# A change to a kernel

A Trainium2 kernel in raw Bass. Each change is traced through the code before it is run; then its result is given, and at the end why.

## The inputs

From the reference program:

~~~python
kernel_name = 'mk_decoder_preln_d2_seqx_r8_5553f2'
~~~

The reference program's inputs, by name, type and shape:

~~~text
x: float32 [16, 128, 128]
ctx_768: float32 [16, 128, 96]
L0_attn_w_qkv: float32 [128, 384]
L0_attn_w_out: float32 [128, 128]
L0_attn_b_out: float32 [128]
L0_xattn_Wq: float32 [128, 128]
L0_xattn_bq: float32 [128]
L0_xattn_Wk: float32 [96, 128]
L0_xattn_bk: float32 [128]
L0_xattn_Wv: float32 [96, 128]
L0_xattn_bv: float32 [128]
L0_xattn_Wo: float32 [128, 128]
L0_xattn_bo: float32 [128]
L0_ffn_Wg: float32 [128, 8]
L0_ffn_bg: float32 [8]
L0_ffn_W1: float32 [8, 128, 512]
L0_ffn_b1: float32 [8, 512]
L0_ffn_W2: float32 [8, 512, 128]
L0_ffn_b2: float32 [8, 128]
L1_attn_Wq: float32 [128, 1024]
L1_attn_Wkv: float32 [128, 2048]
L1_attn_Wo: float32 [1024, 128]
L1_xattn_Wv: float32 [64, 128]
L1_xattn_bv: float32 [64]
L1_xattn_Wt: float32 [64, 96]
L1_xattn_bt: float32 [64]
L1_ffn_w_gate: float32 [352, 128]
L1_ffn_w_up: float32 [352, 128]
L1_ffn_w_down: float32 [128, 352]
~~~

## The kernel

This version passes the check below. Parts that the changes do not touch are left out, as marked.

~~~python
from contextlib import ExitStack
import concourse.bass as bass
from concourse import mybir
F32 = mybir.dt.float32
F32R = mybir.dt.float32r
BF16 = mybir.dt.bfloat16
ALU = mybir.AluOpType
ACT = mybir.ActivationFunctionType
AX = mybir.AxisListType
B = 16
S = 128
D = 128
C = 96
E = 8
H = 16
HD = D // H
NG = 4
# ... lines 18 to 21 left out
def wait(eng, sem, t, per=1, plus=0):
    value = per * t + plus
    if isinstance(value, int) and value <= 0:
        return
    eng.wait_ge(sem, value)
# ... lines 27 to 35 left out
def valid(t, count):
    return not isinstance(t, int) or 0 <= t < count
def loop_staged(eng, count, step, ahead=2, behind=1):
# ... lines 39 to 54 left out
def give_back(nc, *stages):
    nc.all_engine_barrier()
    nc.clear_and_free_semaphores([x for s in stages for x in s.values()])
    nc.all_engine_barrier()
def load_block(nc, M, d):
    with ExitStack() as ctx:
        s = semaphores(nc, "load", "x consts cleared stats aggr mv")
        with nc.Block() as block:
            @block.sync
            def _(sp):
                for q in range(4):
                    sp.dma_start(M.x[:, 4 * q:4 * q + 4, :],
                                 d["x"][4 * q:4 * q + 4].rearrange("b p d -> p b d")).then_inc(s["x"], 16)
                sp.wait_ge(s["x"], 64)
            @block.scalar
            def _(act):
                act.dma_start(M.ident[:, :], d["ident"]).then_inc(s["consts"], 16)
                act.dma_start(M.signs[:, :], d["signs"]).then_inc(s["consts"], 16)
                act.wait_ge(s["consts"], 32)
            @block.gpsimd
            def _(pool):
                nc.gpsimd.memset(M.ones[:, :], 1.0).then_inc(s["cleared"], 1)
                nc.gpsimd.memset(M.head_ones[:, :], 0.0).then_inc(s["cleared"], 1)
                for p in range(2):
                    nc.gpsimd.memset(M.kxx[p][:, :, :, :].bitcast(F32), 0.0).then_inc(s["cleared"], 1)
                    nc.gpsimd.memset(M.qxx[p][:, :, :, :].bitcast(F32), 0.0).then_inc(s["cleared"], 1)
                    nc.gpsimd.memset(M.v_exp[p][:, :, :], 0.0).then_inc(s["cleared"], 1)
                pool.wait_ge(s["cleared"], 8)
                nc.gpsimd.memset(diagonal(M.head_ones[:, :].rearrange("p (g c) -> p g c", g=1)), 1.0).then_inc(s["cleared"], 1)
                pool.wait_ge(s["cleared"], 9)
            @block.vector
            def _(dve):
                dve.wait_ge(s["x"], 64)
                with dve.Fori(0, B) as t:
                    wait(dve, s["aggr"], t)
                    nc.vector.bn_stats(M.stats[:, :], M.x[:, t, :]).then_inc(s["stats"], 1)
                    wait(dve, s["stats"], t, plus=1)
                    rest(dve, M)
                    nc.vector.bn_aggr(M.mv1[:, :], M.stats[:, :]).then_inc(s["aggr"], 1)
                    wait(dve, s["aggr"], t, plus=1)
                    nc.vector.tensor_copy(M.mv[:, t, :], M.mv1[:, :]).then_inc(s["mv"], 1)
                dve.wait_ge(s["mv"], B)
def scales_block(nc, M, tag):
    with ExitStack() as ctx:
        s = semaphores(nc, tag, "var root done")
        with nc.Block() as block:
            @block.vector
            def _(dve):
                nc.vector.tensor_scalar(M.rstd[:, :, 0], M.mv[:, :, 1], EPS_LN, None, ALU.add).then_inc(s["var"], 1)
                dve.wait_ge(s["root"], 1)
                nc.vector.reciprocal(M.rstd[:, :, 0], M.root[:, :]).then_inc(s["done"], 1)
                dve.wait_ge(s["done"], 1)
            @block.scalar
            def _(act):
                act.wait_ge(s["var"], 1)
                nc.scalar.activation(M.root[:, :], M.rstd[:, :, 0], ACT.Sqrt).then_inc(s["root"], 1)
def layer0_attention(nc, M, d, tag, cross):
# ... lines 112 to 118 stand in the diff
        wk = sb("wk", [KC, NG, 128])
        wv = sb("wv", [KC, D])
        wo = sb("wo", [D, D])
        bo = sb("bo", [1, D])
        bq = sb("bq", [1, NG, 128])
        xn, xt = sb("xn", [S, D]), sb("xt", [D, S])
        cb, ct = sb("cb", [S, C]), sb("ct", [C + 1, S])
        q_hi, k_hi = sb("q_hi", [128, NG, S], F32R), sb("k_hi", [128, NG, S], F32R)
        qx = [sb(f"qx{p}", [128, NG, S], F32R) for p in range(2)]
        kx = [sb(f"kx{p}", [128, NG, S], F32R) for p in range(2)]
        row = [sb(f"row{p}", [128, H * S], F32R) for p in range(2)]
        side = sb("side", [128, S], F32R)
        sidef = sb("sidef", [128, S])
        upper = sb("upper", [128, NG * S], BF16)
# ... lines 133 to 135 left out
        mt = sb("mt", [H, S], F32R)
        mt_lo = sb("mt_lo", [H, S], F32R)
        lt, lt_hi, lt_lo = sb("lt", [H, S]), sb("lt_hi", [H, S], F32R), sb("lt_lo", [H, S], F32R)
        probs = [sb(f"probs{p}", [S, NG, NG * S]) for p in range(2)]
        rden, on = sb("rden", [128, S]), sb("on", [128, S])
        kxx, qxx, v_exp, ones, x, ident = M.kxx, M.qxx, M.v_exp, M.ones, M.x, M.ident
        floor = M.floor
# ... lines 143 to 148 stand in the diff
            def _(sp):
                sp.dma_start(wq[:, :, :], d[tag + "_wq"]).then_inc(s["weights"], 16)
                sp.dma_start(wk[:, :, :], d[tag + "_wk"]).then_inc(s["weights"], 16)
                sp.dma_start(wv[:, :], d[tag + "_wv"]).then_inc(s["weights"], 16)
                sp.dma_start(wo[:, :], d[tag + "_wo"]).then_inc(s["weights"], 16)
                sp.dma_start(bo[:, :], d[tag + "_bo"]).then_inc(s["weights"], 16)
                if cross:
                    sp.dma_start(bq[:, :, :], d[tag + "_bq"]).then_inc(s["weights"], 16)
                    sp.dma_start(sidef[:, :], d["two_rows"]).then_inc(s["weights"], 16)
                else:
                    sp.dma_start(sidef[:, :], d["causal_side"]).then_inc(s["weights"], 16)
                    sp.dma_start(upperf[:, :], d["causal_upper"]).then_inc(s["weights"], 16)
# ... lines 161 to 171 stand in the diff
                        r = slice(32 * j, 32 * j + 32)
                        sp.dma_start(kxx[p][r, :, j, :].bitcast(F32), kx[p][r, :, :].bitcast(F32)).then_inc(s["kxx"], 16)
                def spread_rows(t, p):
                    wait(sp, s["mt"], t, plus=1)
                    sp.dma_start(row[p][ROW:ROW + 1, :].bitcast(F32), mt[:, :].bitcast(F32)).then_inc(s["row"], 16)
                    if cross:
                        wait(sp, s["mt_lo"], t, plus=1)
                        sp.dma_start(row[p][1:2, :].bitcast(F32), mt_lo[:, :].bitcast(F32)).then_inc(s["row"], 16)
                        wait(sp, s["lt_lo"], t, plus=1)
                        sp.dma_start(floor[p][0:1, :].bitcast(F32), lt_hi[:, :].bitcast(F32)).then_inc(s["lrow"], 16)
                        sp.dma_start(floor[p][1:2, :].bitcast(F32), lt_lo[:, :].bitcast(F32)).then_inc(s["lrow"], 16)
                sp.wait_ge(s["masks"], MASKS)
                if cross:
                    load_context(0)
                def step(t, p):
# ... lines 187 to 203 stand in the diff
                        nc.tensor.transpose(misc[0:C, 0:S], cb[:, :], ident[:, :]).then_inc(s["ct_ps"], 1)
                def queries(t):
                    wait(pe, s["xt"], t, plus=1)
                    wait(pe, s["kx"], t)
                    for g in range(NG):
                        o = qk_bank[:, g * S:(g + 1) * S]
                        mm = nc.tensor.matmul(o, wq[:, g, :], xt[:, :], start=True, stop=not cross)
# ... lines 211 to 223 stand in the diff
                    mm.then_inc(s["k_ps"], 1)
                def maxima(t, p, g):
                    if g == 0:
                        wait(pe, s["kxx"], t, per=64, plus=64)
                    wait(pe, s["maxed"], t, per=NG, plus=g - 1)
                    o = smax_bank[g % 2]
                    mm = nc.tensor.matmul(o[:, :], qx[p][:, g, :], kxx[p][:, g, :, :], start=True, stop=cross)
                    if not cross:
# ... lines 232 to 241 stand in the diff
                        wait(pe, s["maxed"], t, per=NG, plus=NG)
                    nc.tensor.transpose(misc[0:H, 0:S], m[:, :], ident[:, :]).then_inc(s["mt_ps"], 1)
                def scores(t, p, g):
                    if g == 0:
                        wait(pe, s["qxx"], t, per=64, plus=64)
                        wait(pe, s["row"], t, per=32 if cross else 16, plus=32 if cross else 16)
                        if cross:
                            wait(pe, s["lrow"], t, per=32, plus=32)
                    wait(pe, s["probs"], t, per=NG, plus=g - 1)
                    o = st_bank[g % 2]
                    nc.tensor.matmul(o[:, :], kx[p][:, g, :], qxx[p][:, g, :, :], start=True, stop=False)
                    nc.tensor.matmul(o[:, :], side[:, :], row[p][:, g * 512:(g + 1) * 512],
                                     start=False, stop=True).then_inc(s["st_ps"], 1)
                    if cross:
# ... lines 256 to 309 stand in the diff
                        nc.scalar.activation(ct[0:C, :], misc[0:C, 0:S], ACT.Copy).then_inc(s["ct"], 1)
                def high_queries(t):
                    wait(act, s["q_ps"], t, plus=1)
                    wait(act, s["qx"], t)
                    nc.scalar.activation(q_hi[:, :, :], qk_bank[:, :], ACT.Copy).then_inc(s["q_hi"], 1)
                def high_keys(t):
                    wait(act, s["k_ps"], t, plus=1)
                    wait(act, s["kx"], t)
                    nc.scalar.activation(k_hi[:, :, :], qk_bank[:, :], ACT.Copy).then_inc(s["k_hi"], 1)
                def exps(t, p, g):
                    wait(act, s["pv"], t, plus=-1)
                    wait(act, s["st_ps"], t, per=NG, plus=g + 1)
                    nc.scalar.activation(probs[p][:, g, :], st_bank[g % 2][:, :], ACT.Exp, scale=SCALE0).then_inc(s["probs"], 1)
                def turn_maxima(t):
                    wait(act, s["mt_ps"], t, plus=1)
                    wait(act, s["row"], t, per=32 if cross else 16)
                    nc.scalar.activation(mt[:, :], misc[0:H, 0:S], ACT.Copy).then_inc(s["mt"], 1)
                    if cross:
                        wait(act, s["lt_lo"], t)
                        nc.scalar.activation(lt[:, :], misc[0:H, 0:S], ACT.Exp, bias=M.minus_clamp[0:H, :],
                                             scale=SCALE0).then_inc(s["lt"], 1)
                        wait(act, s["lt"], t, plus=1)
# ... lines 332 to 345 stand in the diff
                    if valid(t, B):
# ... lines 347 to 352 stand in the diff
                grouped = lambda b: b[:, :].rearrange("p (g s) -> p g s", g=NG)
                def normalise(t):
                    wait(dve, s["xt_ps"], t)
                    nc.vector.tensor_scalar(xn[:, :], x[:, t, :], M.mv[:, t, 0:1], M.rstd[:, t, :],
                                            ALU.subtract, ALU.mult).then_inc(s["xn"], 1)
                def stack_queries(t, p):
                    wait(dve, s["q_hi"], t, plus=1)
                    wait(dve, s["st_ps"], t, per=NG, plus=-NG)
                    wait(dve, s["qxx"], t, per=64, plus=-64)
                    nc.vector.scalar_tensor_tensor(qx[p][:, :, :], q_hi[:, :, :].bitcast(F32), M.signs[:, 0:1], grouped(qk_bank),
                                                   ALU.mult, ALU.add).then_inc(s["qx"], 1)
                def stack_keys(t, p):
                    wait(dve, s["k_hi"], t, plus=1)
                    wait(dve, s["kxx"], t, per=64, plus=-64)
                    nc.vector.scalar_tensor_tensor(kx[p][:, :, :], k_hi[:, :, :].bitcast(F32), M.signs[:, 1:2], grouped(qk_bank),
# ... lines 368 to 374 stand in the diff
                    mx = m_raw if cross else m
                    if g == 0:
                        wait(dve, s["m_clip" if cross else "mt_ps"], t)
                    wait(dve, s["smax_ps"], t, per=NG, plus=g + 1)
                    nc.vector.tensor_reduce(mx[:, 4 * g:4 * g + 4], smax_bank[g % 2][:, :].rearrange("p (j k) -> p j k", j=4),
                                            AX.X, ALU.max, negate=True).then_inc(s["maxed"], 1)
                    if cross and g == NG - 1:
                        wait(dve, s["maxed"], t, per=NG, plus=NG)
                        wait(dve, s["mt_ps"], t)
                        nc.vector.tensor_scalar(m[:, :], m_raw[:, :], CLAMP / SCALE0, -CLAMP / SCALE0,
                                                ALU.min, ALU.max).then_inc(s["m_clip"], 1)
                def turn_maxima(t):
                    wait(dve, s["lt"], t, plus=1)
                    wait(dve, s["row"], t, per=32)
                    nc.vector.tensor_tensor(mt_lo[:, :], misc[0:H, 0:S], mt[:, :].bitcast(F32), ALU.subtract).then_inc(s["mt_lo"], 1)
                    wait(dve, s["lt_hi"], t, plus=1)
                    wait(dve, s["lrow"], t, per=32)
                    nc.vector.tensor_tensor(lt_lo[:, :], lt[:, :], lt_hi[:, :].bitcast(F32), ALU.subtract).then_inc(s["lt_lo"], 1)
                def clip(t, p, g):
                    wait(dve, s["probs"], t, per=NG, plus=g + 1)
                    wait(dve, s["l_ps"], t, per=NG, plus=g + 1)
                    nc.vector.scalar_tensor_tensor(probs[p][:, g, :], probs[p][:, g, :], 1.0, l_bank[:, :],
                                                   ALU.min, ALU.max).then_inc(s["clipped"], 1)
                def finish(t):
                    wait(dve, s["pv"], t, plus=1)
                    nc.vector.reciprocal(rden[:, :], pv_bank[:, S:2 * S]).then_inc(s["rden"], 1)
                    wait(dve, s["rden"], t, plus=1)
                    wait(dve, s["y_ps"], t)
                    nc.vector.tensor_tensor(on[:, :], pv_bank[:, 0:S], rden[:, :], ALU.mult).then_inc(s["o_norm"], 1)
                def residual(t):
                    wait(dve, s["y_ps"], t, plus=1)
                    nc.vector.tensor_tensor(x[:, t, :], x[:, t, :], misc[:, 0:D], ALU.add).then_inc(s["x_done"], 1)
                    wait(dve, s["x_done"], t, plus=1)
                    row_statistics(nc, M, dve, s, t)
# ... lines 409 to 411 left out
                for p in range(2):
                    if cross:
                        nc.vector.memset(row[p][:, :].bitcast(F32), 0.0).then_inc(s["masks"], 1)
                        nc.vector.memset(floor[p][:, :].bitcast(F32), 0.0).then_inc(s["masks"], 1)
                    else:
                        nc.vector.tensor_scalar(row[p][:, :].rearrange("p (h q) -> p h q", h=H),
                                                ident[:, :].rearrange("p (a q) -> p a q", a=1).broadcast_to([S, H, S]),
                                                -BIG, None, ALU.mult).then_inc(s["masks"], 1)
                if cross:
                    nc.vector.memset(ct[C:C + 1, :], 1.0).then_inc(s["masks"], 1)
                    nc.vector.memset(M.minus_clamp[:, :], -CLAMP).then_inc(s["masks"], 1)
                else:
                    nc.vector.tensor_scalar(upper[:, :].rearrange("p (j k) -> p j k", j=4),
                                            upperf[:, :].rearrange("p (a k) -> p a k", a=1).broadcast_to([S, 4, S]),
# ... lines 426 to 449 stand in the diff
                        expand_values(t + 2, p)
                    if valid(t + 3, B):
                        normalise(t + 3)
                loop_staged(dve, B, step)
                dve.wait_ge(s["mv"], B)
    M.mv, M.mv_next = M.mv_next, M.mv
    return s
# ... lines 457 to 459 left out
def gate_block(nc, M, d):
    with ExitStack() as ctx:
        sb = lambda n, shape, dt=F32: ctx.enter_context(nc.sbuf_tensor(f"gate_{n}", shape, dt))
        s = semaphores(nc, "gate", """load w2 xn xt_ps xt hi lo logit_ps logits step exps sel_ps selt b2_ps x_done
            w_hi w_lo""")
        wg, bg, b2, falling = sb("wg", [D, E]), sb("bg", [1, E]), sb("b2", [E, D]), sb("falling", [S, E])
        xn, xt = [sb(f"xn{j}", [S, D]) for j in range(4)], sb("xt", [D, 4 * S])
# ... lines 467 to 472 left out
        with nc.Block() as block:
            @block.sync
            def _(sp):
                for n, t in (("gate_wg", wg), ("gate_bg", bg), ("gate_b2", b2), ("falling", falling)):
                    sp.dma_start(t[:, :], d[n]).then_inc(s["load"], 16)
                sp.dma_start(M.w1[:, :, :], d["w1"]).then_inc(s["w2"], 16)
                sp.dma_start(M.w2[:, :, :, :], d["w2"]).then_inc(s["w2"], 16)
                sp.dma_start(M.b1[:, :, :], d["b1"]).then_inc(s["w2"], 16)
                sp.wait_ge(s["w2"], 48)
            @block.gpsimd
            def _(pool):
                pass
            @block.tensor
            def _(pe):
                pe.wait_ge(s["load"], 64)
                with pe.Fori(0, NB) as q:
                    wait(pe, s["hi"], q)
                    wait(pe, s["lo"], q)
                    for j in range(4):
                        wait(pe, s["xn"], q, per=4, plus=j + 1)
                        nc.tensor.transpose(turn[:, j * S:(j + 1) * S], xn[j][:, :], M.ident[:, :]).then_inc(s["xt_ps"], 1)
                    wait(pe, s["xt"], q, plus=1)
                    wait(pe, s["logits"], q)
                    for j in range(4):
                        o = logit_bank[:, j * E:(j + 1) * E]
                        nc.tensor.matmul(o, xt[:, j * S:(j + 1) * S], wg[:, :], start=True, stop=False)
                        mm = nc.tensor.matmul(o, M.ones[0:1, 0:S], bg[:, :], start=False, stop=True)
                    mm.then_inc(s["logit_ps"], 1)
                pe.wait_ge(s["step"], 19)
                with pe.Fori(0, NB) as q:
                    wait(pe, s["x_done"], q, per=4)
                    wait(pe, s["selt"], q)
                    for j in range(4):
                        wait(pe, s["xn"], q, per=4, plus=4 * NB + j + 1)
                        nc.tensor.transpose(selt_bank[0:E, j * S:(j + 1) * S], xn[j][:, 0:E], M.ident[:, :]).then_inc(s["sel_ps"], 1)
                    wait(pe, s["selt"], q, plus=1)
                    for j in range(4):
                        mm = nc.tensor.matmul(b2_bank[:, j * S:(j + 1) * S], selt[:, j * S:(j + 1) * S], b2[:, :], start=True, stop=True)
                    mm.then_inc(s["b2_ps"], 1)
            @block.scalar
            def _(act):
                with act.Fori(0, NB) as q:
                    wait(act, s["xt_ps"], q, per=4, plus=4)
                    wait(act, s["logit_ps"], q)
                    nc.scalar.activation(xt[:, :], turn[:, :], ACT.Copy).then_inc(s["xt"], 1)
                    nc.scalar.activation(M.xt_hi[:, q, :], turn[:, :], ACT.Copy).then_inc(s["hi"], 1)
# ... lines 519 to 521 left out
                nc.scalar.activation(M.w1_hi[:, :, :], M.w1[:, :, :], ACT.Copy).then_inc(s["w_hi"], 1)
                with act.Fori(0, NB) as q:
                    wait(act, s["sel_ps"], q, per=4, plus=4)
                    wait(act, s["b2_ps"], q)
                    nc.scalar.activation(selt[:, :], selt_bank[0:E, :], ACT.Copy).then_inc(s["selt"], 1)
            @block.vector
            def _(dve):
                with dve.Fori(0, NB) as q:
                    wait(dve, s["xt_ps"], q, per=4)
                    for j in range(4):
                        nc.vector.tensor_scalar(xn[j][:, :], M.x[:, 4 * q + j, :], M.mv[:, 4 * q + j, 0:1],
                                                M.rstd[:, 4 * q + j, :], ALU.subtract, ALU.mult).then_inc(s["xn"], 1)
# ... lines 534 to 574 left out
                dve.wait_ge(s["xt_ps"], 4 * NB)
                with dve.Fori(0, NB) as q:
                    for j in range(4):
                        wait(dve, s["sel_ps"], q, per=4, plus=0)
                        V.tensor_copy(xn[j][:, 0:E], M.sel[:, 4 * q + j, :]).then_inc(s["xn"], 1)
                    wait(dve, s["b2_ps"], q, plus=1)
                    for j in range(4):
                        V.tensor_tensor(M.x[:, 4 * q + j, :], M.x[:, 4 * q + j, :], b2_bank[:, j * S:(j + 1) * S], ALU.add).then_inc(s["x_done"], 1)
                dve.wait_ge(s["x_done"], B)
                dve.wait_ge(s["w_lo"], 1)
def expert_block(nc, M, d):
    with ExitStack() as ctx:
        sb = lambda n, shape, dt=F32: ctx.enter_context(nc.sbuf_tensor(f"experts_{n}", shape, dt))
        s = semaphores(nc, "experts", "up h down x_done stats aggr mv")
# ... lines 589 to 591 left out
        with nc.Block() as block:
            @block.tensor
            def _(pe):
                def up(q, e):
                    for c in range(4):
                        wait(pe, s["h"], q, per=4 * E, plus=4 * e + c - 3)
                        o, w = up_bank[c], slice(c * 128, (c + 1) * 128)
# ... lines 599 to 601 left out
                def down(q, e):
                    wait(pe, s["h"], q, per=4 * E, plus=4 * e + 4)
                    wait(pe, s["x_done"], q, per=4 * E, plus=4 * e - 4)
                    for j in range(4):
                        for c in range(4):
                            mm = nc.tensor.matmul(down_bank[e % 2][:, j * S:(j + 1) * S], h[e % 2][:, c, j * S:(j + 1) * S],
                                                  M.w2[:, e, c, :], start=(c == 0), stop=(c == 3))
                    mm.then_inc(s["down"], 1)
# ... lines 610 to 636 left out
            def _(dve):
                def take(q, e):
                    wait(dve, s["down"], q, per=E, plus=e + 1)
                    for j in range(4):
                        if e > 0:
                            wait(dve, s["x_done"], q, per=4 * E, plus=4 * e + j - 3)
# ... lines 643 to 652 left out
    M.mv, M.mv_next = M.mv_next, M.mv
def turn_block(nc, M, tag, write):
    with ExitStack() as ctx:
        s = semaphores(nc, tag, "xn xt_ps out")
        xn = [ctx.enter_context(nc.sbuf_tensor(f"{tag}_xn{p}", [S, D], F32)) for p in range(2)]
        with nc.Block() as block:
            @block.vector
            def _(dve):
                def pair(t0):
                    for p in range(2):
                        t = t0 + p
                        wait(dve, s["xt_ps"], t0, plus=p - 1)
                        nc.vector.tensor_scalar(xn[p][:, :], M.x[:, t, :], M.mv[:, t, 0:1], M.rstd[:, t, :],
                                                ALU.subtract, ALU.mult).then_inc(s["xn"], 1)
                pairs(dve, B, pair)
            @block.tensor
            def _(pe):
                def pair(t0):
                    for p in range(2):
                        wait(pe, s["xn"], t0, plus=p + 1)
                        wait(pe, s["out"], t0, plus=p - 1)
                        nc.tensor.transpose(M.bank[p][:, 0:S], xn[p][:, :], M.ident[:, :]).then_inc(s["xt_ps"], 1)
                pairs(pe, B, pair)
            @block.scalar
            def _(act):
                def pair(t0):
                    for p in range(2):
                        wait(act, s["xt_ps"], t0, plus=p + 1)
                        nc.scalar.activation(write(t0 + p), M.bank[p][:, 0:S], ACT.Copy).then_inc(s["out"], 1)
                pairs(act, B, pair)
def batch_attention(nc, M, d):
    with ExitStack() as ctx:
# ... lines 685 to 687 left out
        PAIR, HB = H // 2, 64
# ... lines 689 to 695 left out
        row = [sb(f"row{p}", [128, H * S], F32R) for p in range(2)]
# ... lines 697 to 699 left out
        m, mt = sb("m", [S, H]), sb("mt", [H, S], F32R)
        probs = sb("probs", [S, H, S])
        rden, on = sb("rden", [128, 4 * S]), sb("on", [128, PAIR, S])
        xt, yt = M.xt_all, M.yt_all
        smax_bank, st_bank, ring, o_bank, den_bank = M.bank[0:2], M.bank[2:4], (M.bank[4], M.bank[7]), M.bank[5], M.bank[6]
        G = 16
        with nc.Block() as block:
# ... lines 707 to 719 left out
            def _(pool):
                for p in range(2):
                    nc.gpsimd.memset(qe[p][:, :, :, :], 0.0).then_inc(s["masks"], 1)
                with pool.Fori(0, G) as t:
                    wait(pool, s["proj"], t, per=6)
                    nc.gpsimd.tensor_copy(xg[:, :], xt[:, bass.ds(8 * t, 8), :]).then_inc(s["xg"], 1)
            @block.tensor
            def _(pe):
                def project(t, p):
                    wait(pe, s["xg"], t, plus=1)
                    for half in range(2):
# ... lines 731 to 734 left out
                        for r in range(4):
                            mm = nc.tensor.matmul(ring[half][:, r * S:(r + 1) * S], wq[:, 4 * half + r, :], xg[:, :], start=True, stop=True)
                        mm.then_inc(s["proj"], 1)
                    for half in range(2):
                        wait(pe, s["qe"], t, per=4, plus=2 * half + 2)
                        for r in range(4):
                            mm = nc.tensor.matmul(ring[half][:, r * S:(r + 1) * S], wk[:, 4 * half + r, :], xg[:, :], start=True, stop=True)
# ... lines 742 to 746 left out
                def maxima(t, p):
                    wait(pe, s["qb"], t, plus=1)
                    wait(pe, s["kb"], t, plus=1)
                    for g in range(4):
                        wait(pe, s["red"], t, per=4, plus=g - 1)
                        for j in range(4):
                            h = 4 * g + j
                            mm = nc.tensor.matmul(smax_bank[g % 2][:, j * S:(j + 1) * S], qb[:, h // 2, h % 2, :], kb[:, h // 2, :],
                                                  start=True, stop=True)
                        mm.then_inc(s["smax_ps"], 1)
                def turn_maxima(t, p):
                    wait(pe, s["vt"], t, per=2, plus=2)
                    wait(pe, s["maxed"], t, plus=1)
                    nc.tensor.transpose(ring[0][0:H, 0:S], m[:, :], M.ident[:, :]).then_inc(s["mt_ps"], 1)
                def scores(t, p):
# ... lines 762 to 772 left out
                def values(t, p, half):
                    wait(pe, s["probs"], t, per=4, plus=2 * half + 2)
                    wait(pe, s["on"], t, per=2, plus=half)
                    for bank, weights in ((o_bank, vt[p]), (den_bank, None)):
                        for r in range(4):
                            for j in range(2):
                                h = 8 * half + 2 * r + j
                                w = M.ones[:, 0:HB] if weights is None else weights[:, h * HB:(h + 1) * HB]
                                mm = nc.tensor.matmul(bank[HB * j:HB * j + HB, r * S:(r + 1) * S], w, probs[:, h, :], start=True, stop=True)
                    mm.then_inc(s["pv"], 1)
                def result(t, p, more):
                    wait(pe, s["on"], t, per=2, plus=2)
                    if more:
                        wait(pe, s["vt"], t, per=2, plus=4)
                    for r in range(PAIR):
                        mm = nc.tensor.matmul(ring[1][:, 0:S], wo[:, r, :], on[:, r, :], start=(r == 0), stop=(r == PAIR - 1))
                    mm.then_inc(s["y_ps"], 1)
# ... lines 790 to 795 left out
                def step(t, p):
                    project(t + 1, 1 - p)
                    scores(t, p)
                    maxima(t + 1, 1 - p)
                    values(t, p, 0)
                    turn_maxima(t + 1, 1 - p)
                    values(t, p, 1)
                    result(t, p, True)
# ... lines 804 to 810 left out
            def _(act):
# ... lines 812 to 825 left out
                def turn_maxima(t, p):
                    wait(act, s["mt_ps"], t, plus=1)
                    wait(act, s["row"], t, per=16)
                    nc.scalar.activation(mt[:, :], ring[0][0:H, 0:S], ACT.Copy).then_inc(s["mt"], 1)
                def result(t, p):
                    wait(act, s["y_ps"], t, plus=1)
                    nc.scalar.activation(yt[:, bass.ds(8 * t, 8), :], ring[1][:, 0:S].rearrange("p (s i) -> p s i", i=B),
                                         ACT.Copy).then_inc(s["y"], 1)
# ... lines 834 to 837 left out
                def step(t, p):
                    queries(t + 1, 1 - p)
                    exps(t, p)
                    turn_maxima(t + 1, 1 - p)
                    result(t, p)
# ... lines 843 to 847 left out
            def _(dve):
# ... lines 849 to 862 left out
                def maxima(t, p):
# ... lines 864 to 874 left out
                    nc.vector.tensor_reduce(m[:, :], mx[:, :, :], AX.X, ALU.max, negate=True).then_inc(s["maxed"], 1)
# ... lines 876 to 892 left out
                def step(t, p):
                    operands(t + 1, 1 - p)
                    maxima(t + 1, 1 - p)
                    finish(t, p, 0)
                    finish(t, p, 1)
# ... lines 898 to 901 left out
def back_block(nc, M, tag):
    with ExitStack() as ctx:
        s = semaphores(nc, tag, "y_ps x_done stats aggr mv part")
        part = [ctx.enter_context(nc.sbuf_tensor(f"{tag}_part{p}", [D, S], F32)) for p in range(2)]
        with nc.Block() as block:
            @block.scalar
            def _(act):
                def pair(t0):
                    for p in range(2):
                        wait(act, s["y_ps"], t0, plus=p - 1)
                        nc.scalar.activation(part[p][:, :], M.yt_all[:, :, t0 + p], ACT.Copy).then_inc(s["part"], 1)
                pairs(act, B, pair)
            @block.tensor
            def _(pe):
                def pair(t0):
                    for p in range(2):
                        wait(pe, s["part"], t0, plus=p + 1)
                        wait(pe, s["x_done"], t0, plus=p - 1)
                        nc.tensor.transpose(M.bank[p][:, 0:D], part[p][:, :], M.ident[:, :]).then_inc(s["y_ps"], 1)
                pairs(pe, B, pair)
            @block.vector
            def _(dve):
                def pair(t0):
                    for p in range(2):
                        t = t0 + p
                        wait(dve, s["y_ps"], t0, plus=p + 1)
                        nc.vector.tensor_tensor(M.x[:, t, :], M.x[:, t, :], M.bank[p][:, 0:D], ALU.add).then_inc(s["x_done"], 1)
                        wait(dve, s["x_done"], t0, plus=p + 1)
                        row_statistics(nc, M, dve, s, t)
                pairs(dve, B, pair)
                dve.wait_ge(s["mv"], B)
    M.mv, M.mv_next = M.mv_next, M.mv
# ... lines 934 to 940 left out
    nc.vector.tensor_copy(M.mv_next[:, t, :], M.mv1[:, :]).then_inc(s["mv"], 1)
    wait(dve, s["mv"], t, plus=1)
def cosine_block(nc, M, d):
    with ExitStack() as ctx:
# ... lines 945 to 950 left out
        xn, xt, cb, ct = sb("xn", [S, D]), sb("xt", [D, S]), sb("cb", [S, C]), sb("ct", [C, S])
# ... lines 952 to 958 left out
            def _(sp):
                for n, t in (("cos_wv", wv), ("cos_wt", wt), ("cos_bias", bias)):
                    sp.dma_start(t[:, :], d[n]).then_inc(s["load"], 16)
                def context(t, p):
                    wait(sp, s["ct_ps"], t, plus=-1)
                    sp.dma_start(cb[p][:, :], d["ctx"][t, :, :]).then_inc((s["cload0"], s["cload1"])[p], 16)
                loop(sp, lambda: context(0, 0), lambda t, p: context(t + 1, 1 - p), lambda t, p: None)
# ... lines 966 to 970 left out
                    nc.tensor.transpose(x_bank[:, 0:S], xn[p][:, :], M.ident[:, :]).then_inc(s["xt_ps"], 1)
# ... lines 972 to 991 left out
                def step(t, p):
                    front(t + 1, 1 - p)
                    back(t, p)
# ... lines 995 to 1015 left out
                def step(t, p):
                    front(t + 1, 1 - p)
                    back(t, p)
# ... lines 1019 to 1034 left out
                    nc.vector.tensor_tensor(M.x[:, t, :], M.x[:, t, :], cosine[p][:, :], ALU.add).then_inc(s["x_done"], 1)
                    wait(dve, s["x_done"], t, plus=1)
                    row_statistics(nc, M, dve, s, t)
                def step(t, p):
                    front(t + 1, 1 - p)
                    back(t, p)
# ... lines 1041 to 1044 left out
    M.mv, M.mv_next = M.mv_next, M.mv
# ... lines 1046 to 1060 left out
I = 352
IC = (128, 128, 96)
def fp4_rows_block(nc, M, d):
    with ExitStack() as ctx:
# ... lines 1065 to 1067 left out
        xn, a, sign, tmp = (sb(n, [S, B * D]) for n in ("xn", "a", "sign", "tmp"))
# ... lines 1069 to 1073 left out
        with nc.Block() as block:
            @block.sync
            def _(sp):
                sp.dma_start(w[:, :, :], d["mlp_w"]).then_inc(s["load"], 16)
                sp.dma_start(wd[:, :], d["mlp_wd"]).then_inc(s["load"], 16)
# ... lines 1079 to 1115 left out
            def _(pe):
                pe.wait_ge(s["step"], 20)
                for n in range(2):
                    at = 0
                    for c, rows in enumerate(IC):
                        k = (3 * n + c) * D
                        mm = nc.tensor.transpose(M.bank[n][:, at:at + rows], wq[0:rows, k:k + D], M.ident[0:rows, 0:rows])
# ... lines 1123 to 1125 left out
                for c, rows in enumerate(IC):
                    if rows < 128:
                        nc.tensor.transpose(M.bank[2][:, c * D:(c + 1) * D], dq[:, 0:128], M.ident[:, :])
                    mm = nc.tensor.transpose(M.bank[2][0:rows, c * D:(c + 1) * D], dq[:, at:at + rows], M.ident[:, :])
                    at += rows
                mm.then_inc(s["turned"], 1)
def mlp_block(nc, M, d, out):
    with ExitStack() as ctx:
        sb = lambda n, shape, dt=F32: [ctx.enter_context(nc.sbuf_tensor(f"mlp_{n}{p}", shape, dt)) for p in range(2)]
        s = semaphores(nc, "mlp", """xcopy xt_ps xt gate_ps up_ps silu h parts step ht_ps ht y_ps x_done out""")
        xs, xt, g, h, a, sign = sb("xs", [S, D]), sb("xt", [D, S]), sb("g", [S, I]), sb("h", [S, I]), sb("a", [S, I]), sb("sign", [S, I])
# ... lines 1137 to 1141 left out
        with nc.Block() as block:
            @block.gpsimd
            def _(pool):
                def copy(t, p):
                    wait(pool, s["xt_ps"], t, plus=-1)
                    nc.gpsimd.tensor_copy(xs[p][:, :], M.xq[:, t, :]).then_inc(s["xcopy"], 1)
                loop_pairs(pool, B, lambda: copy(0, 0), lambda t, p: copy(t + 1, 1 - p), lambda t, p: None)
            @block.tensor
            def _(pe):
# ... lines 1151 to 1153 left out
                    nc.tensor.transpose(x_bank[:, 0:S], xs[p][:, :], M.ident[:, :]).then_inc(s["xt_ps"], 1)
# ... lines 1155 to 1158 left out
                def back(t, p):
# ... lines 1160 to 1162 left out
                    for c, rows in enumerate(IC):
                        mm = nc.tensor.transpose(ht_bank[0:rows, c * S:(c + 1) * S], hq[p][:, at:at + rows], M.ident[:, :])
# ... lines 1165 to 1168 left out
                    for c, rows in enumerate(IC):
                        mm = nc.tensor.matmul(y_bank[:, 0:D], ht[p][0:rows, c, :], M.down_w[0:rows, c, :], start=(c == 0), stop=(c == 2))
                    mm.then_inc(s["y_ps"], 1)
                def step(t, p):
                    front(t + 1, 1 - p)
                    back(t, p)
# ... lines 1175 to 1197 left out
                def step(t, p):
                    front(t + 1, 1 - p)
                    middle(t + 1, 1 - p)
                    back(t, p)
# ... lines 1202 to 1220 left out
                    nc.vector.tensor_tensor(M.x[:, t, :], M.x[:, t, :], y_bank[:, 0:D], ALU.add).then_inc(s["x_done"], 1)
                def step(t, p):
                    gate(t + 1, 1 - p)
                    quantise(t, p)
                    back(t, p)
# ... lines 1226 to 1230 left out
            def _(sp):
                for q in range(4):
                    sp.wait_ge(s["x_done"], 4 * q + 4)
                    sp.dma_start(out[4 * q:4 * q + 4].rearrange("b p d -> p b d"),
                                 M.x[:, 4 * q:4 * q + 4, :]).then_inc(s["out"], 16)
                sp.wait_ge(s["out"], 64)
# ... lines 1237 to 1241 left out
            def _(sp):
                for q in range(4):
                    sp.dma_start(out[4 * q:4 * q + 4].rearrange("b p d -> p b d"),
                                 M.x[:, 4 * q:4 * q + 4, :]).then_inc(s["out"], 16)
                sp.wait_ge(s["out"], 64)
class Memory:
    pass
def build(nc, d, out, stop=99):
    M = Memory()
    with ExitStack() as ctx:
        sb = lambda n, shape, dt=F32: ctx.enter_context(nc.sbuf_tensor(n, shape, dt))
        M.bank = [ctx.enter_context(nc.psum_tensor(f"bank{i}", [128, 512], F32)) for i in range(8)]
        M.x = sb("x", [S, B, D])
        M.scrap = sb("scrap", [1, 1])
        M.stats, M.mv1 = sb("stats", [S, 6]), sb("mv1", [S, 2])
        M.mv, M.mv_next = sb("mv_a", [S, B, 2]), sb("mv_b", [S, B, 2])
        M.root, M.rstd = sb("root", [S, B]), sb("rstd", [S, B, 1])
        M.ident = sb("ident", [128, 128])
        M.signs = sb("signs", [128, 2])
        M.ones = sb("ones", [128, 128])
        M.head_ones = sb("head_ones", [128, 128])
# ... lines 1263 to 1318 left out
def layout(i):
    import numpy as np
    row = np.arange(128)
# ... lines 1322 to 1345 left out
    HB = 64
# ... lines 1347 to 1363 left out
~~~

## The check

Each version is built for the chip and then run in the instruction-level simulator with its race detector on. The run must end, and the outputs must be finite and agree with the reference within bounds. A version can fail by a data race, a semaphore race, a deadlock, NaN or inf, wrong values, a read of memory that it has not written, or a refusal by the build. The simulator fills memory that was never written with NaN and refuses most reads of bytes that still belong to an earlier tile. The race detector takes semaphore waits and drains, with what follows from them, as order. Queue order serves between TensorE's matmuls and transposes, except in the row-tile case below; on another engine it does not order a compute instruction's write after an earlier compute instruction's read, whatever the distance. It also counts as data races, when nothing orders them, two engines on one PSUM bank and 32-partition quadrant, reads included; two matmuls from different row tiles of one tiling mode into one bank and quadrant; and two Pool instructions in which different Q7 cores both read or both write the same 16 partitions, the cores being counted from each operand's start partition. A wait on an engine's compute instruction covers its earlier compute instructions. Most reads of SBUF or PSUM bytes last written under another tensor's name are refused, padding included.

## Change 1, to the kernel above

~~~diff
--- before.py
+++ after.py
@@ -112,7 +112,7 @@
     with ExitStack() as ctx:
         sb = lambda n, shape, dt=F32: ctx.enter_context(nc.sbuf_tensor(f"{tag}_{n}", shape, dt))
         s = semaphores(nc, tag, """weights masks xn xt_ps xt q_ps q_hi qx qxx k_ps k_hi kx kxx v_ps v_exp
-            smax_ps maxed m_clip mt_ps mt mt_hi mt_lo row st_ps probs pv rden o_norm y_ps x_done stats aggr mv
+            smax_ps maxed m_clip mt_ps mt mt_hi mt_lo row st_ps probs weighted pv rden o_norm y_ps x_done stats aggr mv
             cload ct_ps ct lt_hi lt_lo lt lrow l_ps clipped""")
         KC = C + 1 if cross else D
         wq = sb("wq", [D, NG, 128])
@@ -143,6 +143,8 @@
         MASKS = 7 if cross else 5
         smax_bank, st_bank, qk_bank, pv_bank, l_bank, misc = (
             M.bank[0:2], M.bank[2:4], M.bank[4], M.bank[5], M.bank[6], M.bank[7])
+        xt_bank = misc if cross else l_bank
+        kv = ct if cross else xt
         ROW = 0 if cross else S - 1
         with nc.Block() as block:
             @block.sync
@@ -161,11 +163,6 @@
                 def load_context(t):
                     wait(sp, s["ct_ps"], t)
                     sp.dma_start(cb[:, :], d["ctx"][t, :, :]).then_inc(s["cload"], 16)
-                def spread_queries(t, p):
-                    wait(sp, s["qx"], t, plus=1)
-                    for j in range(4):
-                        r = slice(32 * j, 32 * j + 32)
-                        sp.dma_start(qxx[p][r, :, j, :].bitcast(F32), qx[p][r, :, :].bitcast(F32)).then_inc(s["qxx"], 16)
                 def spread_keys(t, p):
                     wait(sp, s["kx"], t, plus=1)
                     for j in range(4):
@@ -187,17 +184,27 @@
                     if valid(t + 1, B):
                         spread_rows(t + 1, 1 - p)
                     if valid(t + 2, B):
-                        spread_queries(t + 2, p)
                         spread_keys(t + 2, p)
                     if cross and valid(t + 3, B):
                         load_context(t + 3)
                 loop_staged(sp, B, step)
+            @block.gpsimd
+            def _(pool):
+                def spread_queries(t, p):
+                    wait(pool, s["qx"], t, plus=1)
+                    for j in range(4):
+                        r = slice(32 * j, 32 * j + 32)
+                        pool.dma_start(qxx[p][r, :, j, :].bitcast(F32), qx[p][r, :, :].bitcast(F32)).then_inc(s["qxx"], 16)
+                def step(t, p):
+                    if valid(t + 2, B):
+                        spread_queries(t + 2, p)
+                loop_staged(pool, B, step)
             @block.tensor
             def _(pe):
                 def turn_x(t):
                     wait(pe, s["xn"], t, plus=1)
-                    wait(pe, s["x_done"], t, plus=-2)
-                    nc.tensor.transpose(misc[:, 0:S], xn[:, :], ident[:, :]).then_inc(s["xt_ps"], 1)
+                    wait(pe, s["v_exp"], t)
+                    nc.tensor.transpose(xt_bank[:, 0:S], xn[:, :], ident[:, :]).then_inc(s["xt_ps"], 1)
                     if cross:
                         wait(pe, s["cload"], t, per=16, plus=16)
                         wait(pe, s["xt"], t, plus=1)
@@ -211,13 +218,13 @@
                         if cross:
                             mm = nc.tensor.matmul(o, bq[:, g, :], ones[0:1, 0:S], start=False, stop=True)
                     mm.then_inc(s["q_ps"], 1)
-                def keys_values(t):
-                    if cross:
-                        wait(pe, s["ct"], t, plus=1)
-                    kv = ct if cross else xt
+                def project_values(t):
                     if valid(t - 1, B):
                         wait(pe, s["lt_lo" if cross else "mt"], t)
                     nc.tensor.matmul(misc[:, 0:D], kv[:, :], wv[:, :], start=True, stop=True).then_inc(s["v_ps"], 1)
+                def keys(t):
+                    if cross:
+                        wait(pe, s["ct"], t, plus=1)
                     wait(pe, s["qx"], t, plus=1)
                     for g in range(NG):
                         mm = nc.tensor.matmul(qk_bank[:, g * S:(g + 1) * S], wk[:, g, :], kv[:, :], start=True, stop=True)
@@ -232,10 +239,7 @@
                         mm = nc.tensor.matmul(o[:, :], identb[:, :], upper[:, :], start=False, stop=True)
                     mm.then_inc(s["smax_ps"], 1)
                 def turn_maxima(t):
-                    if valid(t + 1, B):
-                        wait(pe, s["ct" if cross else "xt"], t, plus=2)
-                    else:
-                        wait(pe, s["x_done"], t, plus=-1)
+                    wait(pe, s["x_done"], t, plus=-1)
                     if cross:
                         wait(pe, s["m_clip"], t, plus=1)
                     else:
@@ -256,54 +260,65 @@
                         wait(pe, s["clipped"], t, per=NG, plus=g)
                         nc.tensor.matmul(l_bank[:, :], side[:, :], floor[p][:, g * 512:(g + 1) * 512],
                                          start=True, stop=True).then_inc(s["l_ps"], 1)
-                def values(t, p):
-                    wait(pe, s["v_exp"], t, plus=1)
-                    wait(pe, s["clipped" if cross else "probs"], t, per=NG, plus=NG)
-                    wait(pe, s["o_norm"], t)
-                    for part in range(2):
-                        for j in range(4):
-                            for g in range(NG):
-                                w = v_exp[p][:, 4 * g + j, :] if part == 0 else M.head_ones[:, 32 * j:32 * j + 32]
-                                mm = nc.tensor.matmul(pv_bank[32 * g:32 * g + 32, part * S:(part + 1) * S], w,
-                                                      probs[p][:, g, j * S:(j + 1) * S], start=(j == 0), stop=(j == 3))
-                    mm.then_inc(s["pv"], 1)
+                def values(t, p, part):
+                    if part == 0:
+                        wait(pe, s["v_exp"], t, plus=1)
+                        wait(pe, s["clipped" if cross else "probs"], t, per=NG, plus=NG)
+                        wait(pe, s["o_norm"], t)
+                    for j in range(4):
+                        for g in range(NG):
+                            w = v_exp[p][:, 4 * g + j, :] if part == 0 else M.head_ones[:, 32 * j:32 * j + 32]
+                            mm = nc.tensor.matmul(pv_bank[32 * g:32 * g + 32, part * S:(part + 1) * S], w,
+                                                  probs[p][:, g, j * S:(j + 1) * S], start=(j == 0), stop=(j == 3))
+                    mm.then_inc(s["pv" if part else "weighted"], 1)
                 def result(t):
                     wait(pe, s["o_norm"], t, plus=1)
-                    if valid(t + 2, B):
-                        wait(pe, s["v_exp"], t, plus=3)
+                    if valid(t + 3, B):
+                        wait(pe, s["ct" if cross else "xt"], t, plus=4)
+                    else:
+                        wait(pe, s["v_exp"], B)
+                        wait(pe, s["lt_lo" if cross else "mt"], t, plus=2)
                     nc.tensor.matmul(misc[:, 0:D], on[:, :], wo[:, :], start=True, stop=False)
                     nc.tensor.matmul(misc[:, 0:D], ones[0:1, 0:S], bo[:, :], start=False, stop=True).then_inc(s["y_ps"], 1)
                 pe.wait_ge(s["weights"], 16 * 7)
                 pe.wait_ge(s["masks"], MASKS)
                 def step(t, p):
-                    for g in range(NG):
-                        if valid(t + 1, B):
-                            maxima(t + 1, 1 - p, g)
-                        if g == 1 and valid(t - 1, B):
-                            result(t - 1)
-                        if g >= 2 and valid(t, B):
-                            scores(t, p, g - 2)
                     if valid(t + 2, B):
                         turn_x(t + 2)
-                    if valid(t + 1, B):
-                        turn_maxima(t + 1)
+                    if valid(t, B):
+                        scores(t, p, 0)
+                        scores(t, p, 1)
+                    if valid(t - 1, B):
+                        result(t - 1)
                     if valid(t, B):
                         scores(t, p, 2)
                     if valid(t + 2, B):
                         queries(t + 2)
                     if valid(t, B):
                         scores(t, p, 3)
+                    if valid(t + 1, B):
+                        maxima(t + 1, 1 - p, 0)
+                        maxima(t + 1, 1 - p, 1)
                     if valid(t + 2, B):
-                        keys_values(t + 2)
+                        keys(t + 2)
+                    if valid(t + 1, B):
+                        maxima(t + 1, 1 - p, 2)
+                        maxima(t + 1, 1 - p, 3)
                     if valid(t, B):
-                        values(t, p)
+                        values(t, p, 0)
+                    if valid(t + 1, B):
+                        turn_maxima(t + 1)
+                    if valid(t, B):
+                        values(t, p, 1)
+                    if valid(t + 2, B):
+                        project_values(t + 2)
                 loop_staged(pe, B, step)
             @block.scalar
             def _(act):
                 def turn_x(t):
                     wait(act, s["xt_ps"], t, plus=1)
                     wait(act, s["q_ps" if cross else "k_ps"], t)
-                    nc.scalar.activation(xt[:, :], misc[:, 0:S], ACT.Copy).then_inc(s["xt"], 1)
+                    nc.scalar.activation(xt[:, :], xt_bank[:, 0:S], ACT.Copy).then_inc(s["xt"], 1)
                     if cross:
                         wait(act, s["ct_ps"], t, plus=1)
                         wait(act, s["k_ps"], t)
@@ -332,14 +347,11 @@
                         wait(act, s["lrow"], t, per=32)
                         nc.scalar.activation(lt_hi[:, :], lt[:, :], ACT.Copy).then_inc(s["lt_hi"], 1)
                 def step(t, p):
+                    if valid(t + 2, B):
+                        turn_x(t + 2)
                     if valid(t, B):
                         exps(t, p, 0)
                         exps(t, p, 1)
-                    if valid(t + 2, B):
-                        turn_x(t + 2)
-                    if valid(t + 1, B):
-                        turn_maxima(t + 1)
-                    if valid(t, B):
                         exps(t, p, 2)
                     if valid(t + 2, B):
                         high_queries(t + 2)
@@ -347,6 +359,8 @@
                         exps(t, p, 3)
                     if valid(t + 2, B):
                         high_keys(t + 2)
+                    if valid(t + 1, B):
+                        turn_maxima(t + 1)
                 loop_staged(act, B, step)
             @block.vector
             def _(dve):
@@ -368,7 +382,7 @@
                                                    ALU.mult, ALU.add).then_inc(s["kx"], 1)
                 def expand_values(t, p):
                     wait(dve, s["v_ps"], t, plus=1)
-                    wait(dve, s["pv"], t, plus=-1)
+                    wait(dve, s["weighted"], t, plus=-1)
                     o = diagonal(v_exp[p][:, :, :].rearrange("p (g j) c -> p g (j c)", j=4))
                     nc.vector.tensor_copy(o, misc[:, 0:D].rearrange("p (g j c) -> p g j c", g=4, j=4)).then_inc(s["v_exp"], 1)
                 def maxima(t, g):
@@ -426,24 +440,24 @@
                                             -BIG, None, ALU.mult).then_inc(s["masks"], 1)
                     nc.vector.tensor_copy(identb[:, :], ident[:, :]).then_inc(s["masks"], 1)
                 def step(t, p):
-                    for g in range(NG):
-                        if valid(t + 1, B):
-                            maxima(t + 1, g)
-                        if g == 1 and valid(t - 1, B):
-                            residual(t - 1)
                     if cross and valid(t, B):
                         clip(t, p, 0)
                         clip(t, p, 1)
-                    if cross and valid(t + 1, B):
-                        turn_maxima(t + 1)
+                    if valid(t - 1, B):
+                        residual(t - 1)
                     if cross and valid(t, B):
                         clip(t, p, 2)
                     if valid(t + 2, B):
                         stack_queries(t + 2, p)
                     if cross and valid(t, B):
                         clip(t, p, 3)
+                    if valid(t + 1, B):
+                        for g in range(NG):
+                            maxima(t + 1, g)
                     if valid(t + 2, B):
                         stack_keys(t + 2, p)
+                    if cross and valid(t + 1, B):
+                        turn_maxima(t + 1)
                     if valid(t, B):
                         finish(t)
                     if valid(t + 2, B):
~~~

### Trace

1. The hunks, in order:
- A semaphore `weighted` is added in `layer0_attention`.
- `xt_bank` becomes `misc` (bank 7) when cross, else `l_bank` (bank 6). `kv` is hoisted.
- `spread_queries` moves from the SP queue to the Pool queue (`qx` to `qxx`, +16 four times per t).
- PE `turn_x` drops its `x_done` wait for `wait(pe, s["v_exp"], t)` and writes `xt_bank`.
- `keys_values` splits into `project_values` (misc, `v_ps`) and `keys` (`qk_bank`, `k_ps`).
- PE `turn_maxima` keeps only `x_done` plus -1.
- `values` splits by part, with `weighted` for part 0 and `pv` for part 1.
- `result` gets new waits on `xt`/`ct`, or on `v_exp` and `mt`/`lt_lo`.
- The PE, ACT and DVE step orders change. `expand_values` waits on `weighted`.

2. The Pool DMA: are its operands legal and ordered? Both sides are bitcast to F32, so no cast occurs, and a plain copy from the Pool queue is allowed. It waits `qx` ≥ t+1. For t+2 it overwrites `qxx[p]`, read by scores(t). DVE `stack_queries(t+2)` waited `st_ps` ≥ 4(t+2)-4 = 4t+4 before raising `qx`, so all four scores(t) are complete. `qx[p]` itself is overwritten only after `qxx` ≥ 64t'-64. Closed.

3. The turn bank. Non-cross: bank 6 is otherwise unused, since `l_bank` is written only under `if cross`. The previous read of it, ACT `turn_x(t'-1)`, is covered because PE `queries(t'-1)` waited `xt` ≥ t'. Cross: misc was last written on PE by `project_values(t'-1)` and read by `expand_values`; `v_exp` ≥ t' covers that read. The context transpose then waits for `xt` ≥ t'+1 before reusing misc.

4. `project_values` now follows `keys`, so can ACT overwrite `xt` while the value matmul still reads it? ACT `turn_x(t')` waits `k_ps` ≥ t', which no longer covers that matmul. It also waits `xt_ps` ≥ t'+1, raised by a transpose later in PE order than `project_values(t'-1)`. The Trainium skill's TensorE page has matmuls completing in program order, so the read is over. In the cross form, `ct` is covered the same way by `ct_ps`.

5. misc between `turn_maxima(t+1)` and `project_values(t+2)`: the latter waits `mt` (or `lt_lo`) ≥ t+2, meaning index t+1 has been read out. In cross, `lt_lo` follows DVE `mt_lo` and waits `lt_hi`, so every misc reader is done. At t'=0 there is no such wait; cross reached `ct` ≥ 1 in `keys(0)`, and non-cross misc is fresh.

6. misc at `turn_maxima(t+1)`: `x_done` ≥ t means residual(t-1) has read y. First trip t=-1: value -1, no wait. The previous writer is `project_values(0)`, and `turn_x(1)` earlier in that step waited `v_exp` ≥ 1. At t=14, `x_done` ≥ 14 is residual(13), raised in the same step. No gap is found.

7. `v_exp[p]`: `expand_values(t+2)` waits `weighted` ≥ t+1, so values(t, part 0) is complete; part 1 reads only `head_ones`. `probs[p]` still rests on `pv`, raised by part 1. `pv_bank` is rewritten only after `o_norm` ≥ t, and part 1's `start` clears bits of part-0 groups that are already complete.

8. Cycles in a middle step, t=5. PE `turn_x(7)` needs `xn` 8 (DVE step 4) and `v_exp` 7 (DVE step 4). result(4) needs `xt` 8 from ACT's first item. scores 3 needs `probs` 23, and for cross `clipped` 23, which precede on their queues. `keys(7)` needs `qx` 8; DVE `stack_queries(7)` needs `st_ps` 24, and scores(5,3) was issued before `keys`. Maxima 2 needs `maxed` for group 0; DVE reaches maxima after clip 3, before `stack_keys`. `turn_maxima(6)` needs `x_done` 5, from residual(4) earlier in the DVE step. The steady state moves.

9. The tail of `result`, called as `result(t - 1)`, with r = t-1 and B = 16. For r+3 ≥ 16 the branch is
`wait(pe, s["v_exp"], B)` and `wait(pe, s["lt_lo" if cross else "mt"], t, plus=2)`.
- Step 14, r=13: value 15. `turn_maxima(14)` ran in step 13, so the count reaches 15.
- Step 15, r=14: value 16. `turn_maxima(15)` ran in step 14, so the count reaches 16.
- Step 16, r=15: value 17.

Can anything raise the count to 17? `mt` is incremented once per ACT `turn_maxima`, called only under `if valid(t + 1, B)`, so for indices 0 to 15: 16 increments. `lt_lo` is incremented once per DVE `turn_maxima` under `if cross and valid(t + 1, B)`: also 16. No other printed line increments either.

10. Is result(15) really reached with that value? The body of `loop_staged` is left out, but its `behind=1` and the `valid(t - 1, B)` guards call for a step at t=16. If result(15) were never issued, DVE's final `dve.wait_ge(s["mv"], B)` would need residual(15), whose `y_ps` ≥ 16 only result(15) supplies. Could a clamp in `wait` rescue it? `wait` drops only values ≤ 0, and 17 is passed to `wait_ge`. PE stalls there, DVE stalls in residual(15) on `y_ps` 16, and the block never ends.

11. Does a race come earlier? `row[1-p]` for t+1 is written after `mt`, which follows scores(t-1), its last reader. `kxx[p]` for t+2 follows `kx`; maxima(t) read it in the previous step, before `keys(t+2)`. DVE `maxima` group 0 waits `mt_ps` before `m` is reused; in cross it waits `m_clip` before `m_raw` is reused, and the clip itself waits `mt_ps` before it rewrites `m`. Nothing unordered appears.

12. Weighing: the data orders traced hold through the middle trips. The wait for 17 on a semaphore that ends at 16 is certain on every schedule, in the first `layer0_attention` block built. The forecast is a deadlock at the last `result`.

Verdict before the run: it deadlocks (chance of passing: 4 in 100).

### Result

The version failed with a semaphore race.

~~~text
SemaphoreRace: PE (I-305) waits for semaphore $117 self_qxx >= 64, which can be met by Pool (I-215) (incremented it to 16), Pool (I-216) (incremented it to 32), Pool (I-217) (incremented it to 48), Pool (I-218) (incremented it to 64) and also by Pool (I-220) (incremented it to 80), Pool (I-221) (incremented it to 96), Pool (I-222) (incremented it to 112), Pool (I-223) (incremented it to 128): on hardware the wait may pass after either.
~~~

## Trying a fix

PE's wait for `qxx` at 64 is in `scores(0)` and counts Pool's four increments to 64 for index 0. The increments to 80 through 128 belong to index 1. Pool issues them after `qx` reaches 2, but `stack_queries(1)` waits for `qxx` at 0, so nothing orders them after that wait or its increments. Moving `spread_queries` to Pool set this off: it left behind the `mt` wait of `spread_rows`. Each index but the last repeats it, since the DVE count lags two indices. Pool must see 64 t before issuing index t; waiting there leaves DVE free. The other printed SP spreads keep their ordering. Separately, steps 9 and 10 hold: `result(15)` waits for 17 where 16 is the end. Index r+1 needs that wait only while valid.

~~~diff
--- before.py
+++ after.py
@@ -193,4 +193,5 @@
                 def spread_queries(t, p):
                     wait(pool, s["qx"], t, plus=1)
+                    wait(pool, s["qxx"], t, per=64)
                     for j in range(4):
                         r = slice(32 * j, 32 * j + 32)
@@ -278,5 +279,6 @@
                     else:
                         wait(pe, s["v_exp"], B)
-                        wait(pe, s["lt_lo" if cross else "mt"], t, plus=2)
+                        if valid(t + 1, B):
+                            wait(pe, s["lt_lo" if cross else "mt"], t, plus=2)
                     nc.tensor.matmul(misc[:, 0:D], on[:, :], wo[:, :], start=True, stop=False)
                     nc.tensor.matmul(misc[:, 0:D], ones[0:1, 0:S], bo[:, :], start=False, stop=True).then_inc(s["y_ps"], 1)
~~~

Every `qxx` increment of an index now follows all counted increments of the one before, which closes the reported race. Pool waits only for its own issued DMAs, so no cycle arises. `result(14)` still waits for 16; `result(15)` drops the impossible 17, and `o_norm` at 16 covers `residual(14)` reading `misc`. The left-out loop body and an ordering between the Pool and SP DMAs that the old queue supplied remain the risks. Chance of passing: 86 in 100.

The patched version passed the check.

The pass confirms that the patched version has neither the race nor a deadlock; it was not run on a chip. The `qxx` line cures the reported fault by keeping one index's query DMAs in flight at a time. That gives up the overlap of two batches on Pool and keeps the move. No run tested the two hunks apart, so the run does not prove the need for the `valid(t + 1, B)` guard; the arithmetic supports it.

## Why change 1 failed

A wait for a count is sound when each later increment is ordered after the wait or after the increments it counted.

In the passing kernel SP issued both spreads. `spread_rows(0)` waited `mt` ≥ 1 before batch 1, and `mt` followed PE's `kxx` ≥ 64, whose DMAs SP had issued after the query DMAs. That chain needs both groups of DMAs on SP: with the query DMAs on Pool, a full `kxx` count says nothing of them, so the `mt` wait copied to Pool would not have been enough.

A chip could be harmed (not run): the Trainium skill's DMA page says the engines finish independently and that a wait can pass early when two DMAs in flight share a semaphore, so `scores(0)` could read stale `qxx`.

The trace in hindsight. Step 2 went wrong. It took the Pool DMAs as ordered after checking only overwrites of `qxx[p]` and `qx[p]`. It even quoted "`qxx` ≥ 64t'-64", but never put t'=1 in it. That a full count means batch 0 was assumed. The protection that SP's `spread_rows` gave was not listed as lost when the block moved. Step 11 likewise looked only at memory, and step 12 inherited the omission.

A slip in step 8: `scores` 3 at t=5 needs `probs` ≥ 22 (20 + 3 - 1), not 23. Another, harmless, in step 6: in the cross form the last writer of misc before `turn_maxima(0)` is the context transpose of `turn_x(1)`, not `project_values(0)`; its read is covered by the wait for `ct` ≥ 2 in `keys(1)`.

Steps 9 and 10 name a second fault that holds by the code. No run showed it, because the race was reported first and the patched version no longer has the wait for 17.

To carry over. When DMAs sharing one semaphore move to another queue, evaluate for the first two batches what keeps batch 1 from being issued before batch 0's full count has arrived or been awaited. Include the unrelated waits on the old queue that used to do this.
